# A change to a kernel

A Trainium2 kernel in raw Bass. Each change is traced through the code before it is run; then its result is given, and at the end why.

## The inputs

From the reference program:

~~~python
kernel_name = 'mk_pixart_seq_d2_seqx_r8_73e909'
~~~

The reference program's inputs, by name, type and shape:

~~~text
x: float32 [2, 512, 128]
ctx_1024: float32 [2, 77, 128]
cond_1024: float32 [2, 128]
L0_xcond_ln1_g: float32 [128]
L0_xcond_ln1_b: float32 [128]
L0_xcond_aff1_w: float32 [128, 256]
L0_xcond_aff1_b: float32 [256]
L0_xcond_ln2_g: float32 [128]
L0_xcond_ln2_b: float32 [128]
L0_xcond_aff2_w: float32 [128, 256]
L0_xcond_aff2_b: float32 [256]
L0_xcond_sa_qw: float32 [128, 128]
L0_xcond_sa_qb: float32 [128]
L0_xcond_sa_kw: float32 [128, 128]
L0_xcond_sa_kb: float32 [128]
L0_xcond_sa_vw: float32 [128, 128]
L0_xcond_sa_vb: float32 [128]
L0_xcond_sa_ow: float32 [128, 128]
L0_xcond_sa_ob: float32 [128]
L0_xcond_ca_qw: float32 [128, 128]
L0_xcond_ca_qb: float32 [128]
L0_xcond_ca_kw: float32 [128, 128]
L0_xcond_ca_kb: float32 [128]
L0_xcond_ca_vw: float32 [128, 128]
L0_xcond_ca_vb: float32 [128]
L0_xcond_ca_ow: float32 [128, 128]
L0_xcond_ca_ob: float32 [128]
L0_xcond_ffn_w1: float32 [128, 512]
L0_xcond_ffn_b1: float32 [512]
L0_xcond_ffn_w2: float32 [512, 128]
L0_xcond_ffn_b2: float32 [128]
L1_xcond_ln_gamma: float32 [128]
L1_xcond_ln_beta: float32 [128]
L1_xcond_Wq: float32 [128, 128]
L1_xcond_Wk: float32 [128, 128]
L1_xcond_Wv: float32 [128, 128]
L1_xcond_router_W: float32 [384, 3]
L1_xcond_router_b: float32 [3]
L1_xcond_e_w1: float32 [3, 384, 256]
L1_xcond_e_b1: float32 [3, 256]
L1_xcond_e_w2: float32 [3, 256, 128]
L1_xcond_e_b2: float32 [3, 128]
L1_xcond_gate_w1: float32 [384, 128]
L1_xcond_gate_b1: float32 [128]
L1_xcond_gate_w2: float32 [128, 128]
L1_xcond_gate_b2: float32 [128]
L1_xcond_out_w: float32 [128, 128]
L1_xcond_out_b: float32 [128]
~~~

## The kernel

This version passes the check below. Parts that the changes do not touch are left out, as marked.

~~~python
from contextlib import ExitStack
import concourse.bass as bass
from concourse import mybir
F32 = mybir.dt.float32
BF16 = mybir.dt.bfloat16
ALU = mybir.AluOpType
ACT = mybir.ActivationFunctionType
AX = mybir.AxisListType
B, L, D = 2, 512, 128
H, DH = 16, 8
LC = 77
DFF = 512
P = 128
QT = L // P
E, RH = 3, 256
RC = RH // P
NE = E * RC + 1
NF = DFF // P
EPS = 1e-5
SCALE = 1.0 / (DH ** 0.5)
SCALE1 = D ** -0.5
HEADS = 4
GROUPS = H // HEADS
PARTS = 3
Q_RUNS = [(0, 0, 3), (3, 1, 2), (5, 2, 1)]
K_RUNS = [(5, None, 1), (3, None, 2), (0, None, 3)]
STACK_DMAS = 16 * 3
STRIP_DMAS = 16 * 2
STACK = 6 * DH
STRIP = 64
VECTORS = [("ln1_g", 1), ("ln1_b", 1), ("aff1_b", 2), ("ln2_g", 1), ("ln2_b", 1), ("aff2_b", 2),
# ... lines 32 to 35 left out
EARLY = [("vec", sum(n for _, n in VECTORS)), ("aff1_w", 2 * D), ("sa_qw", D), ("sa_kw", D),
         ("sa_vw", D)]
LATE = [("ctxT", B * LC), ("ca_kw", D), ("ca_vw", D), ("Wk", D), ("WqT", D), ("Wv", D),
# ... lines 39 to 41 left out
def places(fields):
    at, out = 0, {}
    for name, n in fields:
        out[name] = at
        at += n
    return out, at
VEC_AT, _ = places(VECTORS)
EARLY_AT, EARLY_N = places(EARLY)
LATE_AT, LATE_N = places(LATE)
SELF, CROSS = 0, 1
TWO_ONES = 1 + 0x3F80 / 2 ** 23
EVENTS = (4 * QT, 4)
OPENING = 2
LEAD = 8
BLOCKS = [(kind, k) for k in range(H // 4) for kind in ("q", "k")]
BUILT = H // 4
FIRST = 4
K_SLOTS = (0, 1, 2, 0, 1, 0)
Q_SLOTS = (0, 0, 0, 1, 1, 2)
ROUND = (0, 1, "M", "M", 2, "V", 3, "M", "M")
WITH_V = ROUND.index("V")
RING = GROUPS
HIDDEN_RING = (3, 6)
CHUNKS = (NE - 1,) + tuple(range(NE - 1))
def plan():
    steps = []
# ... lines 68 to 72 left out
    def maxima(last_unit):
        if todo and units.index(todo[0][0]) < last_unit:
            u, e = todo.pop(0)
            steps.append(("maxima", u, e))
            if e == EVENTS[u[0]] - 1:
                steps.append(("split",) + u)
    def put(n, place, step):
        due.setdefault((n, place), []).append(step)
# ... lines 81 to 102 left out
    for n, step in ((3, "small_ln"), (4, "small_hidden"), (7, "small_router")):
# ... lines 104 to 107 left out
    for n, (unit, kt) in enumerate(rounds):
        kind, b, g = unit
        at = units.index(unit)
        last = kt == (QT if kind == SELF else 1) - 1
# ... lines 112 to 116 left out
            def group_maxima():
                for _ in range(EVENTS[CROSS]):
                    maxima(len(units))
# ... lines 120 to 147 left out
        if last and g % 2 == 1:
# ... lines 149 to 152 left out
            if r == 1:
# ... lines 154 to 156 left out
                if kind == SELF:
# ... lines 158 to 160 left out
                    if b == 0:
                        put(n + 7, len(ROUND) - 1, ("strips_q",))
        for place, token in enumerate(ROUND):
            for step in due.pop((n, place), []):
                if step[0] == "reach":
                    reach = step[1]
                else:
                    steps.append(step)
            if token == "M":
                maxima(reach)
            elif token == "V" and n and unit != (CROSS, 1, 0):
                steps.append(("values",) + rounds[n - 1] + (n - 1,))
            elif token == "V":
                pass
            else:
                steps.append(("scores", unit, kt, n, token))
                steps.append(("exps", unit, kt, n, token))
    steps += [("values",) + rounds[-1] + (len(rounds) - 1,), ("gather", CROSS, 1, 1)]
    steps += [("context", 0), ("natural", CROSS, 1, 1), ("hidden_x", 0, 0), ("normalise", CROSS, 1, 1)]
    steps += [("turn", CROSS, 1), ("hidden_x", 0, 1), ("context_probs", 0), ("project", CROSS, 1), ("residual", CROSS, 1)]
    steps += [("context_value", 0), ("norm", 0, 1), ("moments", 0, 1)]
    steps += [("hidden_ev", 0, 0), ("router", 0), ("hidden_ev", 0, 1)]
    steps += hidden(0, 2, 3)
    steps += [("centre", 0, 1), ("norm_back", 0, 1), ("router_probs", 0)]
    steps += hidden(0, 3, 4) + [("gate", 0)]
    steps += [("ffn1", 1, c) for c in range(NF)]
    steps += hidden(0, 4, 5) + [("expert", 0, 0)]
    steps += [("ffn2", 1, c) for c in range(NF)]
    steps += hidden(0, 5, 6) + [("tanh", 0), ("norm", 1, 1), ("moments", 1, 1)] + hidden(0, 6, 7)
    steps += [("expert", 0, 1), ("centre", 1, 1), ("expert", 0, 2), ("norm_back", 1, 1), ("context", 1), ("out", 0)]
    steps += [("hidden_x", 1, c) for c in range(3)] + [("context_probs", 1)]
    steps += [("hidden_x", 1, 3), ("context_value", 1), ("hidden_x", 1, 4), ("hidden_x", 1, 5)]
    steps += [("hidden_ev", 1, 0), ("router", 1), ("hidden_ev", 1, 1), ("hidden_ev", 1, 2), ("router_probs", 1)]
    steps += [("gate", 1), ("hidden_ev", 1, 3), ("expert", 1, 0), ("hidden_ev", 1, 4), ("tanh", 1), ("hidden_x", 1, 6)]
    steps += [("hidden_ev", 1, 5), ("expert", 1, 1), ("hidden_ev", 1, 6), ("expert", 1, 2), ("out", 1)]
    return steps
def hidden(b, first, end):
    return [(half, b, c) for c in range(first, end) for half in ("hidden_x", "hidden_ev")]
def counts(steps):
    seen, out = {}, []
    for s in steps:
        k = s[0]
        out.append(seen.get(k, 0))
        seen[k] = out[-1] + 1
    return out
def block_program(nc, x_nat, x_T, early, late, router_b, rows, out):
    steps = plan()
    nth = counts(steps)
    TURNS = {"mrows": "mT_out", "natural": "o_out", "turn": "oT_out", "project": "x_out",
             "queries": "rest_qx", "ctx_k": "kxf_out", "ctx_v": "v1_out", "small_ln": "ln_copied",
             "small_hidden": "hidden_copied", "small_router": "router_copied", "fold": "fold_out"}
    bank_reader, before = [], ("v_out", 2)
    for st, n in zip(steps, nth):
        bank_reader.append(before)
        if st == ("queries", 0):
            before = ("qxf_out", 1)
        elif st[0] in TURNS:
            before = (TURNS[st[0]], 1 if st[0] == "queries" else n + 1)
    event_at, ev = {}, 0
    for s in steps:
        if s[0] == "maxima":
            event_at[s[1:]] = ev
            ev += 1
        elif s[0] == "xblock" and s[1] % 2:
            event_at[s] = ev
            ev += 1
    norm_nth = {s[1:]: nth[i] for i, s in enumerate(steps) if s[0] == "norm"}
    residual_nth = {s[1:]: nth[i] for i, s in enumerate(steps) if s[0] == "residual"}
    ROUNDS = sum(s[0] == "scores" for s in steps) // HEADS
    CROSS_1 = ROUNDS - GROUPS
    split_nth = {s[1:]: nth[i] for i, s in enumerate(steps) if s[0] == "split"}
    mrows_nth = {s[1:]: nth[i] for i, s in enumerate(steps) if s[0] == "mrows"}
    queries_nth = {s[1]: nth[i] for i, s in enumerate(steps) if s[0] == "queries"}
    with ExitStack() as ctx:
        def sb(name, shape, dt=F32):
            return ctx.enter_context(nc.sbuf_tensor(name, shape, dt))
        def psum(name, shape, dt=F32):
            return ctx.enter_context(nc.psum_tensor(name, shape, dt))
        def sem(name):
            return ctx.enter_context(nc.semaphore(name))
        xn = sb("xn", [P, B * QT, D])
        xT = sb("xT", [P, B, L])
        w_early = sb("w_early", [P, EARLY_N])
# ... lines 244 to 259 left out
        QS = sb("QS", [P, B, H // 2, L], BF16)
        KS = sb("KS", [P, B, H // 2, L], BF16)
        QX = sb("QX", [P, B, H // 2, L], BF16)
        KX = sb("KX", [P, H // 2, B * LC], BF16)
# ... lines 264 to 273 left out
        VS = sb("VS", [P, B * QT, H, 32])
        VX = sb("VX", [LC, B, H, 32])
        PT = sb("PT", [P, 2, HEADS, L])
        negm = sb("negm", [P, RING, QT, 2, 2])
        mrest = sb("mrest", [P, RING, QT, 2, 2])
        mpart = sb("mpart", [P, RING, QT, 2, PARTS, 2], BF16)
        mT = sb("mT", [PARTS * HEADS, 2, L], BF16)
        U = sb("U", [P, 2, L])
        rden = sb("rden", [P, 2, QT, 8])
        O = sb("O", [P, QT, D])
        OT = sb("OT", [P, L])
        csa = sb("csa", [P, 2])
        kT1 = sb("kT1", [P, B * LC])
        kfold = sb("kfold", [P, B * LC])
        v1 = sb("v1", [LC, B, D])
        hbias = sb("hbias", [P, E * RC + 1, B])
        rbias = sb("rbias", [P, B, E])
        hT = VS[:, :, :, :].rearrange("p (b a) h c -> p b (a h c)", b=B).rearrange("p b (f t) -> p b f t", t=L)
        s1 = sb("s1", [P, B, QT, LC])
        mx1 = sb("mx1", [P, B, QT])
        sum1 = sb("sum1", [P, B, QT])
        rec1 = sb("rec1", [P, B, QT])
        p1T = sb("p1T", [LC, B, L])
        evT = sb("evT", [P, B, L])
        lg = sb("lg", [P, B, QT, E])
        rmx = sb("rmx", [P, B, QT])
        rsum = sb("rsum", [P, B, QT])
        rrec = sb("rrec", [P, B, QT])
        ehf = [w[:, :, :, :].rearrange("p b k t -> p (b k t)").bitcast(F32) for w in (QS, KS)]
        acc = PT[:, 0, 0:2, :]
        gT = PT[:, 0, 2:4, :]
        y = PT[:, 1, 0:2, :]
        S = psum("S", [P, 3, 512])
        ST = psum("ST", [P, 3, 512])
        UP = psum("UP", [P, 512])
        MB = psum("MB", [P, 512])
        MB16 = MB[:, :].bitcast(BF16)
        def bank(b, i):
            n = 4 * b + i
            if n < 4:
                return ST[:, n, :] if n < 3 else S[:, 2, :]
            return [S[:, 0, :], S[:, 1, :], UP[:, :], MB[:, :]][n - 4]
        def block_bank(n):
            if n < FIRST:
                return [ST[:, 2, :], S[:, 2, :], ST[:, 0, :], MB[:, :]][n]
            return [ST[:, 1, :], ST[:, 2, :], ST[:, 0, :]][(n - FIRST) % 3]
        def mlp_bank(b, c):
            return S[:, c % 2, :] if b == 0 else bank(b, c)
        def mlp_out_bank(b):
            return S[:, 0, :] if b == 0 else bank(b, 3)
        def eh(b, c):
            return ehf[b][:, c * L:(c + 1) * L]
        def norm_bank(site, b, i):
            return S[:, i, :] if (site, b) == (1, 0) else bank(b, i)
        def hidden_bank(b, c):
            if b == 0:
                return bank(0, c % HIDDEN_RING[0])
            return [bank(1, 0), bank(1, 1), bank(0, 2), bank(0, 3), bank(0, 0), bank(0, 1)][c % HIDDEN_RING[1]]
        def expert_bank(b, e):
            return [bank(0, 3), bank(0, 1), bank(0, 2)][e] if b == 0 else [bank(1, 3), bank(1, 1), bank(0, 2)][e]
        def gate_bank(b):
            return bank(0, 3) if b == 0 else bank(1, 2)
        scr_q = nc.dram_tensor("scr_q", [B + 1, 6, P, L], BF16, kind="Internal").ap()
        scr_k = nc.dram_tensor("scr_k", [B, 6, P, L], BF16, kind="Internal").ap()
        scr_kx = nc.dram_tensor("scr_kx", [6, P, B * LC], BF16, kind="Internal").ap()
        def ve(name, i=0, n=1):
            at = EARLY_AT["vec"] + VEC_AT[name] + i
            return w_early[:, at:at + n]
        def we(name, i=0, n=D):
            at = EARLY_AT[name] + i * D
            return w_early[:, at:at + n]
        def wl(name, i=0, n=D):
            at = LATE_AT[name] + i * D
            return w_late[:, at:at + n]
        names = """ld_x0 ld_x1 ld_early ld_qkv ld_xT ld_late ld_small ident16_set ident_set consts ones_set vs_set late_set zeros_set
            selq_zero selk_zero selq_set selk_set kones_set
            aff_ready aff_out stats_out rstd_in rstd_out bn_out normed_out normT_ready xnT_out0 xnT_out1
            q_ready k_ready v_ready q1_out k1_out v_out q2_out k2_out rest_q rest_k q3_out k3_out
            block_ready block_act block_dve qf_ready qf_out split1
            stack_q0 stack_k0 strips_0 stack_q1 stack_k1 stack_qx0 stack_kx strips_1_0 strips_1_1 strips_qx0_0 strips_qx0_1 xblock_ready xblock_act
            ctx_ready ctx_v_ready kxf_out split_x strips_kx vx_out kT1_out v1_out
            ln_ready hidden_ready router_ready ln_copied hidden_copied router_copied
            mod_step mod2_step mod2_out small_out
            s_ready max_out mp1 mp2 mparts mrows_ready mT_out mrows_in0 mrows_in1
            st_ready exp_out u_ready u_out nat_ready rden_out o_out turn_ready oT_out
            proj_ready x_out qx_ready qx1_out qxf_out split_qx rest_qx qx2_out qx3_out
            n_ready n_stats n_aggr n_var n_rstd n_normed nT_ready nT_out0 nT_out1
            f_ready f_out f2_ready x3_out l_s_ready l_max l_sub l_exp l_sum l_rec l_p l_pT l_pT_out
            l_ev l_ev_out r_ready r_lg r_mx r_sub r_exp r_sum r_rec r_p
            fold_ready fold_out x3_nat a0_step a0_out
            e_ready e_out gate_ready gate_sum gate_out expert_ready acc_step acc_out t_out y_out
            stored""".split()
        s = {n: sem(n) for n in names}
        block = ctx.enter_context(nc.Block())
        def stack(eng, scr, dense, runs, done, parts):
            for at, first, times in runs:
                name, n = parts[times - 1 if first is None else first]
                eng.wait_ge(s[name], n)
                if first is None:
                    src = dense[:, 0:times, :]
                else:
                    src = dense[:, first:first + 1, :].to_broadcast([P, times, dense.shape[2]])
                eng.dma_start(scr[at:at + times].rearrange("i p t -> p i t"), src).then_inc(done, 16)
        def strips(eng, dst, scr, done, k0=0, k1=H // 2):
            for q in range(2):
                src = scr[:, 64 * q:64 * q + 64, :].rearrange("i (d k) t -> i d k t", d=DH)
                eng.dma_start(dst[STRIP * q:STRIP * q + STACK, k0:k1, :].rearrange("p k t -> p (k t)"),
                              src[:, :, k0:k1, :].rearrange("i d k t -> i d (k t)")).then_inc(done, 16)
        @block.sync
        def _(sp):
            sp.dma_start(xn[:, 0:QT, :], x_nat[:, 0:QT, :]).then_inc(s["ld_x0"], 16)
            sp.dma_start(w_early[:, 0:EARLY_AT["sa_qw"]], early[:, 0:EARLY_AT["sa_qw"]]).then_inc(s["ld_early"], 16)
            sp.dma_start(w_early[:, EARLY_AT["sa_qw"]:], early[:, EARLY_AT["sa_qw"]:]).then_inc(s["ld_qkv"], 16)
            sp.dma_start(xn[:, QT:B * QT, :], x_nat[:, QT:B * QT, :]).then_inc(s["ld_x1"], 16)
            sp.dma_start(w_late[:, :], late).then_inc(s["ld_late"], 16)
            sp.dma_start(xT[:, :, :], x_T).then_inc(s["ld_xT"], 16)
            sp.dma_start(rb_row[:, :], router_b).then_inc(s["ld_small"], 16)
            sp.dma_start(wide_rows[:, :, :], rows).then_inc(s["ld_small"], 16)
            for i, step in enumerate(steps):
                if step[0] == "mrows":
                    kind, b, g = step[1:]
                    n = nth[i]
                    sp.wait_ge(s["mT_out"], n + 1)
                    dst = QS if kind == SELF else QX
                    for q in range(2):
                        row = STRIP * q + STACK
                        sp.dma_start(dst[row:row + PARTS, b, 2 * g:2 * g + 2, :],
                                     mT[2 * PARTS * q:2 * PARTS * (q + 1), n % 2, :]
                                     ).then_inc(s[f"mrows_in{n % 2}"], 16)
                elif step[0] == "stack1":
                    stack(sp, scr_q[1], part1[:, 0, :, :], Q_RUNS, s["stack_q1"], [("split1", x) for x in (1, 3, 4)])
                    stack(sp, scr_k[1], part1[:, 1, :, :], K_RUNS, s["stack_k1"], [("split1", x) for x in (5, 7, 8)])
                elif step[0] == "strips1":
                    k = step[1] * GROUPS
                    sp.wait_ge(s["stack_q1"], STACK_DMAS)
                    strips(sp, QS[:, 1, :, :], scr_q[1], s[f"strips_1_{step[1]}"], k, k + GROUPS)
                    sp.wait_ge(s["late_set"], 1)
                    sp.wait_ge(s["stack_k1"], STACK_DMAS)
                    strips(sp, KS[:, 1, :, :], scr_k[1], s[f"strips_1_{step[1]}"], k, k + GROUPS)
                elif step[0] == "stack_x":
                    stack(sp, scr_kx, partx[:, :, :], K_RUNS, s["stack_kx"], [("split_x", x) for x in (1, 3, 4)])
                elif step[0] == "strips_x":
                    sp.wait_ge(s["ones_set"], 2)
                    sp.wait_ge(s["stack_kx"], STACK_DMAS)
                    strips(sp, KX[:, :, :], scr_kx, s["strips_kx"])
            for b in range(B):
                for half in range(2):
                    sp.wait_ge(s["y_out"], 2 * b + half + 1)
                    sp.dma_start(out[b, half * L // 2:(half + 1) * L // 2, :].rearrange("(t p) d -> p t d", p=P),
                                 y[:, b, half * L // 2:(half + 1) * L // 2].rearrange("p (t d) -> p t d", d=D)
                                 ).then_inc(s["stored"], 16)
            sp.wait_ge(s["stored"], 2 * 16 * B)
        @block.gpsimd
        def _(pool):
            g = nc.gpsimd
            def select_ones(t, n, sem, pattern):
                pool.wait_ge(s["zeros_set"], n)
                g.affine_select(out=t, in_=t, compare_op=ALU.not_equal, fill=1.0, base=0, pattern=pattern,
                                channel_multiplier=1).then_inc(sem, 1)
# ... lines 433 to 438 left out
            def ones_columns(t, sem):
                v = t.rearrange("p a (r s j) c -> p (a r) s j c", s=2, j=HEADS)
                for sl in range(2):
                    g.memset(v[:, :, sl, :, 16 * sl + DH], 1.0).then_inc(sem, 1)
# ... lines 443 to 448 left out
            def parts_of(full, dense, sem, n):
                g.tensor_copy(dense[:, 0, :], full).then_inc(sem, 1)
                pool.wait_ge(sem, n + 1)
                g.tensor_tensor(full, full, dense[:, 0, :], ALU.subtract).then_inc(sem, 1)
                pool.wait_ge(sem, n + 2)
                g.tensor_copy(dense[:, 1, :], full).then_inc(sem, 1)
                pool.wait_ge(sem, n + 3)
                g.tensor_tensor(dense[:, 2, :], full, dense[:, 1, :], ALU.subtract).then_inc(sem, 1)
            for i, step in enumerate(steps):
# ... lines 458 to 509 left out
                elif step[0] == "small_router":
# ... lines 511 to 515 left out
                    g.tensor_scalar(lnA[:, 1, :], aff[:, 1, 0, :], ve("ln2_g"), None, ALU.mult)
                    g.tensor_scalar(lnB[:, 1, :], aff[:, 1, 0, :], ve("ln2_b"), None, ALU.mult).then_inc(s["mod2_step"], 1)
                    pool.wait_ge(s["mod2_step"], 2)
                    g.tensor_tensor(lnB[:, 1, :], lnB[:, 1, :], aff[:, 1, 1, :], ALU.add).then_inc(s["mod2_out"], 1)
                    at = 2 * B
                    g.tensor_tensor(csa[:, 0:1], smalls[:, at:at + 1], ve("sa_ob"), ALU.add)
# ... lines 522 to 535 left out
        def _(pe):
# ... lines 537 to 545 left out
            def warm():
                for _ in range(OPENING):
                    mm(UP[:, :], ident16[:, :], wide, start=True, stop=True)
            warm()
            def turn_in(b, dst):
                for t in range(QT):
                    pe.wait_ge(s["normed_out"], b * QT + t + 1)
                    last = nc.tensor.transpose(dst[:, t * P:(t + 1) * P], normed[:, b * QT + t, :], ident[:, :])
                last.then_inc(s["normT_ready"], 1)
            def project_v(b, dst):
                for t in range(QT):
                    last = mm(dst[:, t * P:(t + 1) * P], xnT[:, b, t * P:(t + 1) * P], we("sa_vw"), start=True, stop=True)
                last.then_inc(s["v_ready"], 1)
# ... lines 559 to 564 left out
            def block_part(n, p):
                kind, k = BLOCKS[n]
                sel, j = (selq, 0) if kind == "q" else (selk, 1)
                return mm(block_bank(n), sel[:, p, k, :], part[:, j, p, :], start=(p == 0), stop=(p == PARTS - 1))
# ... lines 569 to 571 left out
            for p, (qs, ks) in enumerate((("q1_out", "k1_out"), ("q2_out", "k2_out"), ("q3_out", "k3_out"))):
                for j, done in enumerate((qs, ks)):
                    pe.wait_ge(s[done], 1)
                    for n in range(j, FIRST, 2):
                        last = block_part(n, p)
# ... lines 577 to 656 left out
            for i, step in enumerate(steps):
# ... lines 658 to 675 left out
                elif kind == "xblock":
# ... lines 677 to 689 left out
                    for p, out in enumerate(("qx1_out", "qx2_out", "qx3_out")):
                        if k == 0:
                            pe.wait_ge(s[out], 1)
                        last = mm(dst, selq[:, p, k, :], part[:, 0, p, :], start=(p == 0), stop=(p == PARTS - 1))
                    last.then_inc(s[done], 1)
                elif kind == "turn_in":
                    turn_in(1, UP[:, :])
# ... lines 697 to 712 left out
                elif kind == "ctx_k":
                    pe.wait_ge(s["ld_late"], 16)
                    ctxT = wl("ctxT", 0, B * LC)
                    mm(MB[:, 0:B * LC], wl("ca_kw"), ctxT, start=True, stop=True)
                    mm(MB[:, B * LC:2 * B * LC], wl("Wk"), ctxT, start=True, stop=True).then_inc(s["ctx_ready"], 1)
                elif kind == "ctx_v":
                    for b in range(B):
# ... lines 720 to 723 left out
                elif kind == "small_ln":
# ... lines 725 to 730 left out
                    mm(MB[:, at:at + 1], wl("sa_ow"), ve("sa_vb"), start=True, stop=True)
                    mm(MB[:, at + 1:at + 2], wl("ca_ow"), ve("ca_vb"), start=True, stop=True).then_inc(s["ln_ready"], 1)
                elif kind == "small_hidden":
                    for c in range(E * RC + 1):
# ... lines 735 to 775 left out
                elif kind == "project":
                    pe.wait_ge(s["oT_out"], nth[i] + 1)
                    mm(MB[:, :], wl("sa_ow" if step[1] == SELF else "ca_ow"), OT[:, :], start=True, stop=True).then_inc(s["proj_ready"], 1)
                elif kind == "queries":
                    b = step[1]
                    pe.wait_ge(s["x_out"], b + 1)
                    mm(MB[:, :], wl("ca_qw"), xT[:, b, :], start=True, stop=True).then_inc(s["qx_ready"], 1)
                elif kind == "norm":
                    site, b = step[1:]
# ... lines 785 to 801 left out
                elif kind == "ffn1":
# ... lines 803 to 807 left out
                    elif b == 0 and c >= 2:
                        pe.wait_ge(s["f_out"], c - 1)
                    mm(mlp_bank(b, c), wl("ffn_w1", c), xnT[:, b, :], start=True, stop=True).then_inc(s["f_ready"], 1)
                elif kind == "ffn2":
                    b, c = step[1:]
                    pe.wait_ge(s["f_out"], NF * (b + 1) if c == 0 else NF * b + c + 1)
                    last = mm(mlp_out_bank(b), wl("ffn_w2", c), hT[:, b, c, :], start=(c == 0), stop=(c == NF - 1))
                    if c == NF - 1:
                        last.then_inc(s["f2_ready"], 1)
                elif kind == "context":
# ... lines 818 to 821 left out
                    for t in range(QT):
                        last = mm(bank(b, 2)[:, t * LC:(t + 1) * LC], xnT[:, b, t * P:(t + 1) * P],
                                  kfold[:, b * LC:(b + 1) * LC], start=True, stop=True)
                    last.then_inc(s["l_s_ready"], 1)
                elif kind == "context_probs":
                    b = step[1]
                    pe.wait_ge(s["l_p"], b + 1)
                    for t in range(QT):
                        last = nc.tensor.transpose(bank(b, 3)[0:LC, t * P:(t + 1) * P], s1[:, b, t, :], ident[:, :])
                    last.then_inc(s["l_pT"], 1)
                elif kind == "context_value":
                    b = step[1]
                    pe.wait_ge(s["l_pT_out"], b + 1)
                    mm(bank(b, 2), v1[:, b, :], p1T[:, b, :], start=True, stop=True).then_inc(s["l_ev"], 1)
                elif kind == "router":
                    b = step[1]
                    pe.wait_ge(s["l_ev_out"], b + 1)
                    for t in range(QT):
                        o = bank(b, 3)[:, t * E:(t + 1) * E]
                        mm(o, xnT[:, b, t * P:(t + 1) * P], router_w(w_late, 0), start=True, stop=False)
                        last = mm(o, evT[:, b, t * P:(t + 1) * P], router_w(w_late, 1), start=False, stop=True)
                    last.then_inc(s["r_ready"], 1)
                elif kind == "hidden_x":
                    b, at = step[1:]
                    if at >= HIDDEN_RING[b]:
                        pe.wait_ge(s["e_out"], b * NE + at - HIDDEN_RING[b] + 1)
                    elif b == 1 and at >= 2:
                        pe.wait_ge(*((s["acc_out"], 3), (s["acc_out"], 1), (s["e_out"], NE), (s["acc_out"], 2))[at - 2])
                    mm(hidden_bank(b, at), e_w1(wl, CHUNKS[at], 0), xnT[:, b, :], start=True, stop=False)
                elif kind == "hidden_ev":
                    b, at = step[1:]
                    pe.wait_ge(s["l_ev_out"], b + 1)
                    mm(hidden_bank(b, at), e_w1(wl, CHUNKS[at], 1), evT[:, b, :], start=False, stop=True).then_inc(s["e_ready"], 1)
                elif kind == "gate":
                    b = step[1]
                    pe.wait_ge(s["e_out"], b * NE + 1)
                    if b == 0:
                        pe.wait_ge(s["r_lg"], 1)
                    for t in range(QT):
                        last = mm(gate_bank(b)[:, t * D:(t + 1) * D], eh(b, NE - 1)[:, t * P:(t + 1) * P], wl("gate_w2"), start=True, stop=True)
                    last.then_inc(s["gate_ready"], 1)
                elif kind == "expert":
                    b, e = step[1:]
                    if e == 0:
                        pe.wait_ge(s["fold_out"], 3)
                        pe.wait_ge(*((s["gate_sum"], 1), (s["r_lg"], B))[b])
                    pe.wait_ge(s["e_out"], b * NE + CHUNKS.index(RC * e + RC - 1) + 1)
                    for t in range(QT):
                        for r in range(RC):
                            last = mm(expert_bank(b, e)[:, t * D:(t + 1) * D], eh(b, RC * e + r)[:, t * P:(t + 1) * P],
                                      wl("e_w2", RC * e + r), start=(r == 0), stop=(r == RC - 1))
                    last.then_inc(s["expert_ready"], 1)
        @block.scalar
        def _(act):
            a = nc.scalar.activation
            def first_part(ps, bias, dense, out_sem):
                a(dense, ps, ACT.Identity, bias=bias).then_inc(out_sem, 1)
            act.wait_ge(s["ident16_set"], 1)
            act.wait_ge(s["selk_zero"], 1)
            for slot, p in enumerate(K_SLOTS):
                nc.scalar.copy(slot_of(selk, p, slot), dense_columns(ident16)).then_inc(s["selk_set"], 1)
            act.wait_ge(s["ld_early"], 16)
            act.wait_ge(s["aff_out"], 1)
            act.wait_ge(s["normT_ready"], 1)
            a(xnT[:, 0, :], ST[:, 0, :], ACT.Identity, bias=lnB[:, 0, 0:1], scale=lnA[:, 0, 0:1]).then_inc(s["xnT_out0"], 1)
            def values_out(b, ps):
                act.wait_ge(s["v_ready"], b + 1)
                act.wait_ge(s["vs_set"], 3 * b + 3)
                dst = VS[:, b * QT:(b + 1) * QT, :, :].rearrange("p a (r s j) c -> p (a r) s j c", s=2, j=HEADS)
                src = ps.rearrange("p (ar s j d) -> p ar s j d", s=2, j=HEADS, d=DH)
                for sl in range(2):
                    nc.scalar.copy(dst[:, :, sl, :, 16 * sl:16 * sl + DH], src[:, :, sl, :, :]).then_inc(s["v_out"], 1)
            act.wait_ge(s["q_ready"], 1)
            first_part(S[:, 0, :], ve("sa_qb"), part[:, 0, 0, :], s["q1_out"])
            act.wait_ge(s["k_ready"], 1)
            first_part(S[:, 1, :], ve("sa_kb"), part[:, 1, 0, :], s["k1_out"])
            act.wait_ge(s["rest_q"], 1)
            nc.scalar.copy(part[:, 0, 1, :], rest[:, 0, :]).then_inc(s["q2_out"], 1)
            act.wait_ge(s["rest_k"], 1)
            nc.scalar.copy(part[:, 1, 1, :], rest[:, 1, :]).then_inc(s["k2_out"], 1)
            def block_out(n, ready):
                kind, k = BLOCKS[n]
                act.wait_ge(s["block_ready"], ready)
                if kind == "q":
                    a(QS[:, 0, k, :], block_bank(n), ACT.Identity).then_inc(s["block_act"], 1)
                else:
                    a(KS[:, 0, k, :], block_bank(n), ACT.Identity, bias=kones[:, :]).then_inc(s["block_act"], 1)
# ... lines 909 to 911 left out
            block_out(3, 4)
            for i, step in enumerate(steps):
                kind = step[0]
                if kind == "exps":
# ... lines 916 to 920 left out
                    act.wait_ge(s["st_ready"], k + 1)
                    a(PT[0:rows, n % 2, j, :], ST[0:rows, k % 3, :], ACT.Exp, scale=SCALE).then_inc(s["exp_out"], 1)
                elif kind == "block":
                    block_out(step[1], step[1] + 1)
# ... lines 925 to 1003 left out
                elif kind == "context_probs":
                    b = step[1]
                    act.wait_ge(s["l_pT"], b + 1)
                    nc.scalar.copy(p1T[:, b, :], bank(b, 3)[0:LC, :]).then_inc(s["l_pT_out"], 1)
                elif kind == "context_value":
                    b = step[1]
                    act.wait_ge(s["l_ev"], b + 1)
                    nc.scalar.copy(evT[:, b, :], bank(b, 2)).then_inc(s["l_ev_out"], 1)
                elif kind == "router":
                    b = step[1]
                    act.wait_ge(s["r_sub"], b + 1)
                    a(lg[:, b, :, :], lg[:, b, :, :], ACT.Exp).then_inc(s["r_exp"], 1)
                elif kind == "hidden_ev":
                    b, at = step[1:]
                    c = CHUNKS[at]
                    act.wait_ge(s["e_ready"], nth[i] + 1)
                    a(eh(b, c), hidden_bank(b, at), ACT.Silu, bias=hbias[:, c, b:b + 1]).then_inc(s["e_out"], 1)
                elif kind == "fold" and step[1] < 2:
                    at, n = 4 * step[1], min(4, E * RC - 4 * step[1]) * D
                    act.wait_ge(s["fold_ready"], step[1] + 1)
                    nc.scalar.copy(wl("e_w2", at, n), MB[:, 0:n]).then_inc(s["fold_out"], 1)
                elif kind == "moments" and step[1] == 1:
                    b = step[2]
                    act.wait_ge(s["n_stats"], nth[i] + 1)
                    nc.scalar.copy(xn[:, b * QT:(b + 1) * QT, :], norm_bank(1, b, 0).rearrange("p (t d) -> p t d", d=D)).then_inc(s["x3_nat"], 1)
                elif kind == "tanh":
                    b = step[1]
                    act.wait_ge(s["gate_sum"], b + 1)
                    a(gT[:, b, :], gT[:, b, :], ACT.Tanh, scale=0.5).then_inc(s["gate_out"], 1)
        @block.vector
        def _(dve):
# ... lines 1035 to 1040 left out
            v.tensor_reduce(kones[:, :], ident16[:, :].rearrange("p (q c) -> p q c", q=2)[:, :, STACK:STACK + PARTS],
                            AX.XY, ALU.add).then_inc(s["kones_set"], 1)
            def moments_in(b):
                dve.wait_ge(s[f"ld_x{b}"], 16)
                for t in range(b * QT, (b + 1) * QT):
                    v.bn_stats(stats[:, t, :], xn[:, t, :]).then_inc(s["bn_out"], 1)
                for t in range(b * QT, (b + 1) * QT):
                    dve.wait_ge(s["bn_out"], t + 1)
                    last = v.bn_aggr(mv[:, t, :], stats[:, t, :])
                last.then_inc(s["stats_out"], 1)
                dve.wait_ge(s["stats_out"], b + 1)
                v.tensor_scalar(rstd[:, b * QT:(b + 1) * QT], mv[:, b * QT:(b + 1) * QT, 1], EPS, None, ALU.add).then_inc(s["rstd_in"], 1)
            def normalise_in(b):
                dve.wait_ge(s["rstd_out"], b + 1)
                for t in range(b * QT, (b + 1) * QT):
                    v.tensor_scalar(normed[:, t, :], xn[:, t, :], mv[:, t, 0:1], rstd[:, t:t + 1],
                                    ALU.subtract, ALU.mult).then_inc(s["normed_out"], 1)
            moments_in(0)
            normalise_in(0)
# ... lines 1060 to 1062 left out
            def later_parts(ps, bias, dense, rem, n, outs):
                first, r, second, third = [s[x] for x in outs]
                dve.wait_ge(first, n)
                v.scalar_tensor_tensor(rem, ps, bias, dense[:, 0, :], ALU.add, ALU.subtract).then_inc(r, 1)
                dve.wait_ge(r, n)
                v.tensor_copy(dense[:, 1, :], rem).then_inc(second, 1)
                dve.wait_ge(second, n)
                v.tensor_tensor(dense[:, 2, :], rem, dense[:, 1, :], ALU.subtract).then_inc(third, 1)
            for j, (first, bias, r) in enumerate((("q1_out", "sa_qb", "rest_q"), ("k1_out", "sa_kb", "rest_k"))):
                dve.wait_ge(s[first], 1)
                v.scalar_tensor_tensor(rest[:, j, :], S[:, j, :], ve(bias), part[:, j, 0, :], ALU.add, ALU.subtract).then_inc(s[r], 1)
                if j == 0:
                    normalise_in(1)
# ... lines 1076 to 1079 left out
            dve.wait_ge(s["kones_set"], 1)
            v.tensor_scalar(KS[:, 0, 0, :], block_bank(1), kones[:, :], None, ALU.add).then_inc(s["block_dve"], 1)
            for i, step in enumerate(steps):
                kind = step[0]
# ... lines 1084 to 1115 left out
                elif kind == "residual":
# ... lines 1117 to 1119 left out
                    if n == 0:
                        dve.wait_ge(s["ld_xT"], 16)
                        dve.wait_ge(s["small_out"], 1)
                    v.scalar_tensor_tensor(xT[:, b, :], MB[:, :], csa[:, k:k + 1], xT[:, b, :], ALU.add, ALU.add).then_inc(s["x_out"], 1)
                elif step == ("rests", 1):
                    later_parts(MB[:, :], ve("ca_qb"), part[:, 0, :, :], rest[:, 0, :], 1,
                                ("qx1_out", "rest_qx", "qx2_out", "qx3_out"))
                elif kind == "moments":
# ... lines 1128 to 1137 left out
                    dve.wait_ge(s["n_aggr"], n + 1)
                    v.tensor_scalar(rstd[:, b * QT:(b + 1) * QT], mv[:, b * QT:(b + 1) * QT, 1], EPS, None, ALU.add).then_inc(s["n_var"], 1)
                elif kind == "centre":
                    site, b = step[1:]
                    dve.wait_ge(s["n_rstd"], norm_nth[site, b] + 1)
                    if site:
                        dve.wait_ge(s["x3_nat"], b + 1)
                    for t in range(QT):
                        k = b * QT + t
# ... lines 1147 to 1150 left out
                elif kind == "ffn2" and step[2] == NF - 1:
                    b = step[1]
                    dve.wait_ge(s["f2_ready"], b + 1)
                    v.scalar_tensor_tensor(xT[:, b, :], mlp_out_bank(b), ve("ffn_b2"), xT[:, b, :], ALU.add, ALU.add).then_inc(s["x3_out"], 1)
                elif kind == "context":
                    b = step[1]
                    sc = bank(b, 2)[:, 0:QT * LC].rearrange("p (t k) -> p t k", t=QT)
                    dve.wait_ge(s["l_s_ready"], b + 1)
                    v.tensor_reduce(mx1[:, b, :], sc, AX.X, ALU.max).then_inc(s["l_max"], 1)
                    dve.wait_ge(s["l_max"], b + 1)
                    v.tensor_tensor(s1[:, b, :, :], sc, mx1[:, b, :].unsqueeze(2).to_broadcast([P, QT, LC]), ALU.subtract).then_inc(s["l_sub"], 1)
                elif kind == "context_probs":
                    b = step[1]
                    dve.wait_ge(s["l_exp"], b + 1)
                    v.tensor_reduce(sum1[:, b, :], s1[:, b, :, :], AX.X, ALU.add).then_inc(s["l_sum"], 1)
                    dve.wait_ge(s["l_sum"], b + 1)
                    v.reciprocal(rec1[:, b, :], sum1[:, b, :]).then_inc(s["l_rec"], 1)
                    dve.wait_ge(s["l_rec"], b + 1)
                    v.tensor_tensor(s1[:, b, :, :], s1[:, b, :, :], rec1[:, b, :].unsqueeze(2).to_broadcast([P, QT, LC]), ALU.mult).then_inc(s["l_p"], 1)
                elif kind == "router":
                    b = step[1]
                    dve.wait_ge(s["r_ready"], b + 1)
                    v.tensor_tensor(lg[:, b, :, :], bank(b, 3)[:, 0:QT * E].rearrange("p (t e) -> p t e", t=QT),
                                    rbias[:, b, :].unsqueeze(1).to_broadcast([P, QT, E]), ALU.add).then_inc(s["r_lg"], 1)
                    dve.wait_ge(s["r_lg"], b + 1)
                    v.tensor_reduce(rmx[:, b, :], lg[:, b, :, :], AX.X, ALU.max).then_inc(s["r_mx"], 1)
                    dve.wait_ge(s["r_mx"], b + 1)
                    v.tensor_tensor(lg[:, b, :, :], lg[:, b, :, :], rmx[:, b, :].unsqueeze(2).to_broadcast([P, QT, E]), ALU.subtract).then_inc(s["r_sub"], 1)
                elif kind == "router_probs":
                    b = step[1]
                    dve.wait_ge(s["r_exp"], b + 1)
                    v.tensor_reduce(rsum[:, b, :], lg[:, b, :, :], AX.X, ALU.add).then_inc(s["r_sum"], 1)
                    dve.wait_ge(s["r_sum"], b + 1)
                    v.reciprocal(rrec[:, b, :], rsum[:, b, :]).then_inc(s["r_rec"], 1)
                    dve.wait_ge(s["r_rec"], b + 1)
                    v.tensor_tensor(lg[:, b, :, :], lg[:, b, :, :], rrec[:, b, :].unsqueeze(2).to_broadcast([P, QT, E]), ALU.mult).then_inc(s["r_p"], 1)
                    dve.wait_ge(s["r_p"], b + 1)
                    dve.wait_ge(s["fold_out"], 3)
                    for t in range(QT):
                        last = v.tensor_scalar(acc[:, b, t * D:(t + 1) * D], b2f[:, 0, :], lg[:, b, t, 0:1], None, ALU.mult)
                    last.then_inc(s["a0_step"], 1)
                    for e in range(1, E):
                        dve.wait_ge(s["a0_step"], 2 * b + e)
                        for t in range(QT):
                            at = acc[:, b, t * D:(t + 1) * D]
                            last = v.scalar_tensor_tensor(at, b2f[:, e, :], lg[:, b, t, e:e + 1], at, ALU.mult, ALU.add)
                        last.then_inc(s["a0_step" if e < E - 1 else "a0_out"], 1)
                elif kind == "fold" and step[1] == 2:
                    dve.wait_ge(s["fold_ready"], 3)
                    dve.wait_ge(s["ld_small"], 32)
                    v.tensor_tensor(b2f[:, :, :], MB[:, 0:E * D].rearrange("p (e d) -> p e d", e=E),
                                    wide_rows[:, 1, :].unsqueeze(1).to_broadcast([P, E, D]), ALU.add).then_inc(s["fold_out"], 1)
                elif kind == "gate":
                    b = step[1]
                    dve.wait_ge(s["gate_ready"], b + 1)
                    v.tensor_tensor(gT[:, b, :].rearrange("p (t d) -> p t d", d=D), gate_bank(b).rearrange("p (t d) -> p t d", d=D),
                                    wide_rows[:, 0, :].unsqueeze(1).to_broadcast([P, QT, D]), ALU.add).then_inc(s["gate_sum"], 1)
                elif kind == "expert":
                    b, e = step[1:]
                    dve.wait_ge(s["expert_ready"], b * E + e + 1)
                    dve.wait_ge(*((s["a0_out"], b + 1) if e == 0 else (s["acc_out"], b * E + e)))
                    for t in range(QT):
                        at = acc[:, b, t * D:(t + 1) * D]
                        last = v.scalar_tensor_tensor(at, expert_bank(b, e)[:, t * D:(t + 1) * D], lg[:, b, t, e:e + 1], at, ALU.mult, ALU.add)
                    last.then_inc(s["acc_out"], 1)
                elif kind == "out":
                    b = step[1]
                    dve.wait_ge(s["acc_out"], E * (b + 1))
                    dve.wait_ge(s["gate_out"], b + 1)
                    halves = [slice(h * L // 2, (h + 1) * L // 2) for h in range(2)]
                    for h in halves:
                        v.scalar_tensor_tensor(y[:, b, h], gT[:, b, h], 1.0, acc[:, b, h], ALU.add, ALU.mult).then_inc(s["t_out"], 1)
                    dve.wait_ge(s["x3_nat"], b + 1)
                    for n, h in enumerate(halves):
                        dve.wait_ge(s["t_out"], 2 * b + n + 1)
                        v.scalar_tensor_tensor(y[:, b, h].rearrange("p (t d) -> p t d", d=D), y[:, b, h].rearrange("p (t d) -> p t d", d=D),
                                               0.5, xn[:, b * QT + 2 * n:b * QT + 2 * n + 2, :], ALU.mult, ALU.add).then_inc(s["y_out"], 1)
def e_w1(wl, c, part):
    if c == E * RC:
        return wl("gate_w1", part)
    return wl("e_w1", (part * E + c // RC) * RC + c % RC)
def router_w(w_late, part):
    at = LATE_AT["router_W"] + part * E
    return w_late[:, at:at + E]
def slot_of(sel, p, slot):
    return sel[:, p, :, :].rearrange("p k (q c) -> p k q c", q=2)[:, :, :, slot * DH:(slot + 1) * DH]
def dense_columns(ident16):
    return ident16[:, :].rearrange("p (q d k) -> p k q d", q=2, d=DH)
def last_round(steps, gather):
    _, kind, b, r = gather
    return max(s[3] for s in steps if s[0] == "values" and s[1] == (kind, b, 2 * r + 1))
def modulation(dve, v, s, aff, lnA, lnB, ps, ve, site, bias, g, bb, out_sem):
    for i in range(2):
        last = v.tensor_scalar(aff[:, site, i, :], ps[:, B * i:B * i + B], ve(bias, i), None, ALU.add)
    last.then_inc(s["mod_step"], 1)
    dve.wait_ge(s["mod_step"], 2 * site + 1)
    v.tensor_scalar(lnA[:, site, :], aff[:, site, 0, :], ve(g), None, ALU.mult)
    v.tensor_scalar(lnB[:, site, :], aff[:, site, 0, :], ve(bb), None, ALU.mult).then_inc(s["mod_step"], 1)
    dve.wait_ge(s["mod_step"], 2 * site + 2)
    v.tensor_tensor(lnB[:, site, :], lnB[:, site, :], aff[:, site, 1, :], ALU.add).then_inc(out_sem, 1)
def kernel(**inputs):
    import numpy as np
# ... lines 1253 to 1262 left out
    def wide(w):
        n = w.shape[0] // P
        return w.reshape(n, P, -1).transpose(1, 0, 2).reshape(P, -1)
    vec = np.concatenate([(a["cond_1024"] if n == "cond" else a[n]).reshape(k, P).T for n, k in VECTORS], axis=1)
    late = dict(a, ctxT=a["ctx_1024"].reshape(B * LC, D).T, WqT=a["Wq"].T, ffn_w2=wide(a["ffn_w2"]),
                router_W=wide(a["router_W"]), gate_w1=wide(a["gate_w1"]),
                e_w1=a["e_w1"].reshape(E, 3, P, RH).transpose(2, 1, 0, 3).reshape(P, -1),
                e_w2=a["e_w2"].reshape(E * RH, D).T)
    feeds = {
        "x_nat": a["x"].reshape(B * QT, P, D).transpose(1, 0, 2),
# ... lines 1273 to 1280 left out
    args = [nc.dram_tensor(k, v.shape, mybir.dt.from_np(v.dtype), kind="ExternalInput").ap() for k, v in feeds.items()]
    out = nc.dram_tensor("out_T", (B, L, D), F32, kind="ExternalOutput").ap()
# ... lines 1283 to 1286 left out
~~~

## The check

Each version is built for the chip and then run in the instruction-level simulator with its race detector on. The run must end, and the outputs must be finite and agree with the reference within bounds. A version can fail by a data race, a semaphore race, a deadlock, NaN or inf, wrong values, a read of memory that it has not written, or a refusal by the build. The simulator fills memory that was never written with NaN and refuses most reads of bytes that still belong to an earlier tile. The race detector takes semaphore waits and drains, with what follows from them, as order. Queue order serves between TensorE's matmuls and transposes, except in the row-tile case below; on another engine it does not order a compute instruction's write after an earlier compute instruction's read, whatever the distance. It also counts as data races, when nothing orders them, two engines on one PSUM bank and 32-partition quadrant, reads included; two matmuls from different row tiles of one tiling mode into one bank and quadrant; and two Pool instructions in which different Q7 cores both read or both write the same 16 partitions, the cores being counted from each operand's start partition. A wait on an engine's compute instruction covers its earlier compute instructions. Most reads of SBUF or PSUM bytes last written under another tensor's name are refused, padding included.

## Change 1, to the kernel above

~~~diff
--- before.py
+++ after.py
@@ -191,8 +191,8 @@
     steps += [("hidden_x", 1, c) for c in range(3)] + [("context_probs", 1)]
     steps += [("hidden_x", 1, 3), ("context_value", 1), ("hidden_x", 1, 4), ("hidden_x", 1, 5)]
     steps += [("hidden_ev", 1, 0), ("router", 1), ("hidden_ev", 1, 1), ("hidden_ev", 1, 2), ("router_probs", 1)]
-    steps += [("gate", 1), ("hidden_ev", 1, 3), ("expert", 1, 0), ("hidden_ev", 1, 4), ("tanh", 1), ("hidden_x", 1, 6)]
-    steps += [("hidden_ev", 1, 5), ("expert", 1, 1), ("hidden_ev", 1, 6), ("expert", 1, 2), ("out", 1)]
+    steps += [("gate", 1), ("hidden_ev", 1, 3), ("expert", 1, 0), ("tanh", 1), ("hidden_ev", 1, 4), ("hidden_x", 1, 6)]
+    steps += [("shares",), ("hidden_ev", 1, 5), ("hidden_ev", 1, 6), ("last_expert", 1), ("last_expert", 2)]
     return steps
 def hidden(b, first, end):
     return [(half, b, c) for c in range(first, end) for half in ("hidden_x", "hidden_ev")]
@@ -303,6 +303,7 @@
         acc = PT[:, 0, 0:2, :]
         gT = PT[:, 0, 2:4, :]
         y = PT[:, 1, 0:2, :]
+        share = PT[:, 1, 2:4, :]
         S = psum("S", [P, 3, 512])
         ST = psum("ST", [P, 3, 512])
         UP = psum("UP", [P, 512])
@@ -331,6 +332,8 @@
             return [bank(1, 0), bank(1, 1), bank(0, 2), bank(0, 3), bank(0, 0), bank(0, 1)][c % HIDDEN_RING[1]]
         def expert_bank(b, e):
             return [bank(0, 3), bank(0, 1), bank(0, 2)][e] if b == 0 else [bank(1, 3), bank(1, 1), bank(0, 2)][e]
+        def last_bank(e, t):
+            return [bank(0, 3), bank(0, 0)][e - 1] if t // 2 else expert_bank(1, e)
         def gate_bank(b):
             return bank(0, 3) if b == 0 else bank(1, 2)
         scr_q = nc.dram_tensor("scr_q", [B + 1, 6, P, L], BF16, kind="Internal").ap()
@@ -361,7 +364,7 @@
             f_ready f_out f2_ready x3_out l_s_ready l_max l_sub l_exp l_sum l_rec l_p l_pT l_pT_out
             l_ev l_ev_out r_ready r_lg r_mx r_sub r_exp r_sum r_rec r_p
             fold_ready fold_out x3_nat a0_step a0_out
-            e_ready e_out gate_ready gate_sum gate_out expert_ready acc_step acc_out t_out y_out
+            e_ready e_out gate_ready gate_sum gate_out expert_ready close_step acc_out t_out y_out
             stored""".split()
         s = {n: sem(n) for n in names}
         block = ctx.enter_context(nc.Block())
@@ -871,6 +874,15 @@
                             last = mm(expert_bank(b, e)[:, t * D:(t + 1) * D], eh(b, RC * e + r)[:, t * P:(t + 1) * P],
                                       wl("e_w2", RC * e + r), start=(r == 0), stop=(r == RC - 1))
                     last.then_inc(s["expert_ready"], 1)
+                elif kind == "last_expert":
+                    e = step[1]
+                    pe.wait_ge(s["e_out"], NE + CHUNKS.index(RC * e + RC - 1) + 1)
+                    for t in range(QT):
+                        for r in range(RC):
+                            last = mm(last_bank(e, t)[:, t * D:(t + 1) * D], eh(1, RC * e + r)[:, t * P:(t + 1) * P],
+                                      wl("e_w2", RC * e + r), start=(r == 0), stop=(r == RC - 1))
+                        if t % 2:
+                            last.then_inc(s["expert_ready"], 1)
         @block.scalar
         def _(act):
             a = nc.scalar.activation
@@ -1213,6 +1225,30 @@
                         at = acc[:, b, t * D:(t + 1) * D]
                         last = v.scalar_tensor_tensor(at, expert_bank(b, e)[:, t * D:(t + 1) * D], lg[:, b, t, e:e + 1], at, ALU.mult, ALU.add)
                     last.then_inc(s["acc_out"], 1)
+                elif kind == "shares":
+                    dve.wait_ge(s["gate_out"], B)
+                    v.tensor_scalar(gT[:, 1, :], gT[:, 1, :], 1.0, 0.5, ALU.add, ALU.mult).then_inc(s["close_step"], 1)
+                    dve.wait_ge(s["close_step"], 1)
+                    dve.wait_ge(s["acc_out"], E + 1)
+                    v.tensor_tensor(y[:, 1, :], gT[:, 1, :], acc[:, 1, :], ALU.mult).then_inc(s["close_step"], 1)
+                    for e in range(1, E):
+                        v.tensor_tensor(share[:, e - 1, :].rearrange("p (t d) -> p t d", d=D), gT[:, 1, :].rearrange("p (t d) -> p t d", d=D),
+                                        lg[:, 1, :, e].unsqueeze(2).to_broadcast([P, QT, D]), ALU.mult).then_inc(s["close_step"], 1)
+                    dve.wait_ge(s["close_step"], 2)
+                    dve.wait_ge(s["x3_nat"], B)
+                    v.tensor_tensor(y[:, 1, :].rearrange("p (t d) -> p t d", d=D), y[:, 1, :].rearrange("p (t d) -> p t d", d=D),
+                                    xn[:, QT:B * QT, :], ALU.add).then_inc(s["close_step"], 1)
+                elif kind == "last_expert":
+                    e = step[1]
+                    halves = [slice(h * L // 2, (h + 1) * L // 2) for h in range(2)]
+                    dve.wait_ge(s["close_step"], E - 1 + e)
+                    done = E + 2 + 4 * (e - 1)
+                    for n, h in enumerate(halves):
+                        dve.wait_ge(s["expert_ready"], E + 2 * e + n)
+                        v.tensor_tensor(share[:, e - 1, h], share[:, e - 1, h], last_bank(e, 2 * n)[:, h], ALU.mult).then_inc(s["close_step"], 1)
+                    for n, h in enumerate(halves):
+                        dve.wait_ge(s["close_step"], done + n + 1)
+                        v.tensor_tensor(y[:, 1, h], y[:, 1, h], share[:, e - 1, h], ALU.add).then_inc(s["close_step" if e == 1 else "y_out"], 1)
                 elif kind == "out":
                     b = step[1]
                     dve.wait_ge(s["acc_out"], E * (b + 1))
~~~

### Trace

1. The hunks in order.
 - Plan tail: `tanh` for b=1 moves ahead of `hidden_ev` 4. `expert` 1 and 2 and `out` for b=1 give way to `("shares",)` and two `last_expert` steps.
 - `share = PT[:, 1, 2:4, :]`: a new view in SBUF.
 - `last_bank(e, t)`: PSUM banks for the last two experts.
 - Semaphore names: `acc_step` becomes `close_step`.
 - TensorE branch `last_expert`: two `expert_ready` increments per expert.
 - Vector branches `shares` and `last_expert`: gT, y, share, lg, xn, `close_step` and `y_out`.

2. Plan order and deadlock. ScalarE now meets `tanh` after `hidden_ev` 3 and waits `gate_sum` ≥ 2. Vector gives that in `gate` 1, after `router_probs` 1, which needs `r_exp` 2 from ScalarE's earlier `router` step. `gate_ready` 2 comes from TensorE's `gate` 1, which needs `e_out` ≥ 8, the first `hidden_ev` of b=1. None of these depends on `hidden_ev` 4. Vector's `expert` 0 needs TensorE's `e_out` ≥ 7+2+1 = 10, that is `hidden_ev` 2, also ahead of `tanh` on ScalarE. `shares` then waits `gate_out` ≥ 2, given by that `tanh`. No cycle. The `hidden_ev` steps keep their order, so `nth[i] + 1` on `e_ready` keeps its meaning.

3. Banks. For b=1, `bank(1, 0..3)` = S0, S1, UP, MB; `bank(0, 0..3)` = ST0, ST1, ST2, S2. Hidden positions 0 to 6 use S0, S1, ST2, S2, ST0, ST1, S0. `last_bank(1, ·)` is S1 for t=0,1 and S2 for t=2,3; `last_bank(2, ·)` is ST2, then ST0. Can a matmul overwrite a hidden result that ScalarE still reads?
 - Expert 1 waits `e_out` ≥ 7 + CHUNKS.index(3) + 1. CHUNKS is (6,0,1,2,3,4,5), so the index is 4 and the value 12: positions 0 to 4 have been read. S1 (position 1) and S2 (position 3) are free.
 - Expert 2 waits 7+6+1 = 14, so all are read; ST2 (position 2) and ST0 (position 4) are free.
 - While expert 1 runs, ScalarE may still read ST1 and S0 for positions 5 and 6. Neither is written.
 Earlier Vector reads of S2 and ST2 for b=0 were covered by the `acc_out` waits in `hidden_x` at positions 3 and 2.

4. Operands of those matmuls. Expert 1 reads `eh(1, 2)` and `eh(1, 3)`, produced at positions 3 and 4 and covered by 12. Expert 2 reads chunks 4 and 5, at positions 5 and 6, covered by 14. Each t has its own start/stop pair over r=0,1. The second t's `start` clears the bank's written bits, not the first t's finished data, as the Trainium skill's PSUM page states, and the first group is closed by then.

5. PSUM between TensorE and Vector. `expert_ready` stands at 3 after b=0 and at 4 after `expert` 0 of b=1. Increments at t=1 and t=3 give 5 and 6 for e=1, 7 and 8 for e=2. Vector waits `E + 2 * e + n`: 5, 6, 7, 8. Matches. At 5 Vector reads S1 while TensorE writes S2; at 6 it reads S2 while TensorE is at ST2; at 7 it reads ST2 while TensorE writes ST0. No bank is shared at any time. The first read takes columns 0:256, which are t=0 and t=1; the second takes 256:512.

6. `close_step`, counted on Vector alone. In `shares`: gT → 1, y product → 2, share[0] → 3, share[1] → 4, y plus xn → 5. In `last_expert` 1: the entry wait is 3−1+1 = 3, so share[0] is written. `done` = 5; the two products give 6 and 7. The adds wait 6 and 7, which also cover the y write at 5, and raise to 8 and 9. In `last_expert` 2: the entry wait is 4, so share[1] is written; `done` = 9; products give 10 and 11; the adds wait 10 and 11, which cover the y adds at 8 and 9, and raise `y_out`. Every value is met by one engine's increments in order, so no semaphore race.

7. Same-engine hazards, since queue order does not protect a write after a read here.
 - In-place gT: earlier writer `tanh`, closed by `gate_out` 2. The gT readers follow `close_step` 1.
 - y product: acc is read after `acc_out` ≥ 4 = 3 + 1, the `expert` 0 increment of b=1.
 - y plus xn: waits 2 for y, and `x3_nat` 2 for xn rows 4 to 7.
 - y adds of e=1 follow the read-modify at 5; those of e=2 follow 8 and 9.
 - lg[:, 1]: last written at `r_p`, on which Vector itself waited at 2. Nothing writes it afterwards.

8. Does anything still use PT[:, 1, 2:4] when `share` is first written? ScalarE writes it in `exps` and TensorE reads it in the attention steps (`values` is left out). Before `shares` Vector has waited `expert_ready` ≥ 4 from TensorE and `gate_out` ≥ 2 from ScalarE, both far later instructions of those engines, and such a wait covers earlier ones. The bytes stay under the tensor PT. acc and gT are in PT[:, 0], y in PT[:, 1, 0:2]; all disjoint. Vector writes each share half in full, on 128 partitions, before reading it.

9. Operand legality. `tensor_scalar(..., 1.0, 0.5, ALU.add, ALU.mult)` is the two-operation form already used in `normalise_in`. `lg[:, 1, :, e].unsqueeze(2).to_broadcast([P, QT, D])` is [128, 4, 128], matching the rearranged gT and share. The products with `last_bank` take one PSUM input and one SBUF input; the Trainium skill's PSUM page permits one PSUM tensor input for VectorE. All operands start at partition 0. No space is added.

10. Values. gT holds tanh(x/2); (gT+1)·0.5 is the gate g. y = g·acc₀ + xn + Σ g·p_e·expert_e for e=1,2, where acc₀ holds the biases and expert 0. That equals the old 0.5·(gT+1)·acc + xn up to rounding.

11. Output. `("out", 0)` raises `y_out` to 1 and 2, and `t_out` is now used only there at 1 and 2. `last_expert` 2 raises 3 and 4, and sync waits `2 * b + half + 1` = 3, 4. The first half's store reads columns 0:256 while Vector writes 256:512; disjoint. `acc_out` ends at 4, and no printed wait asks for more once `("out", 1)` is gone. No printed line uses `acc_step`; the left-out ones cannot be seen.

12. Weighing. No count, bank or hazard disagreed. The riskiest new access is TensorE's write of S2 and ST0 while ScalarE still has hidden chunks to read; it is closed by `pe.wait_ge(s["e_out"], NE + CHUNKS.index(RC * e + RC - 1) + 1)`. The forecast is a pass, with a small remainder for the left-out lines.

Verdict before the run: it passes the check (chance of passing: 93 in 100).

### Result

The version passed the check.

## Why change 1 passed

A near version failed with a data race:

~~~text
PsumBankConflict: PSUM bank conflict (core 0): DVE READ(S) and the earlier PE WRITE(S) both use PSUM bank 1, partitions 0-31, and nothing orders them: the earlier instruction is PE instruction #969 and engine DVE is only synchronized with PE instructions through #965.
Prior Instruction I-2343 :  PE Matmult out=[dt.float32@S_set+896:[[1536, 128], [1, 128]]] in=[dt.float32@w_late_set+5155:[[6179, 128], [1, 128]], dt.float32@KS_set+1920:[[4096, 128], [1, 128]]] start_tensor_calc=False stop_tensor_calc=True tile_size=(128, 128) tile_position=(0, 0)  update:S[expert_ready]++1
[cut]
~~~

From that version to this one:

~~~diff
--- before.py
+++ after.py
@@ -334,5 +334,5 @@
             return [bank(0, 3), bank(0, 1), bank(0, 2)][e] if b == 0 else [bank(1, 3), bank(1, 1), bank(0, 2)][e]
         def last_bank(e, t):
-            return bank(0, 0) if (e, t // 2) == (2, 1) else expert_bank(1, e)
+            return [bank(0, 3), bank(0, 0)][e - 1] if t // 2 else expert_bank(1, e)
         def gate_bank(b):
             return bank(0, 3) if b == 0 else bank(1, 2)
~~~

The change lets Vector start on half of an expert's result while TensorE still computes the other half. `if t % 2:` raises `expert_ready` after t=1 and t=3, and Vector's `dve.wait_ge(s["expert_ready"], E + 2 * e + n)` releases its first read at 5, the t=1 increment of e=1. TensorE may then still be writing t=2 and t=3. This is safe only if those go to another PSUM bank.

`return [bank(0, 3), bank(0, 0)][e - 1] if t // 2 else expert_bank(1, e)` does that: e=1 uses S1 then S2, e=2 uses ST2 then ST0.

In the near version only (2, 1) moved, so e=1 kept both halves in S1. Its message shows this: the PE write at `S_set+896` is S bank 1, column 384, that is t=3, and it carries the `expert_ready` update. Vector was synchronized only through #965; four matmuls later is #969, the t=3, r=1 one. Disjoint columns do not help, because the check counts two engines on one bank and quadrant as a race, and the Trainium skill's PSUM page states the same for the chip.

The other new hazard, reusing S2 and ST0 after ScalarE's hidden reads, is closed by the `e_out` waits 12 and 14.

The trace in hindsight. The forecast was right. Step 5 decided it: counts 5 to 8 against S1, S2, ST2, ST0, with no bank shared by TensorE and Vector. Step 12 ranked the reuse of S2 and ST0 after ScalarE's reads as the riskiest access; the near version's run shows a failure at the half-bank split of step 5 instead, which the trace had also closed. The result settles the doubt in steps 8 and 11 about left-out lines as far as this run goes: no unseen use of PT or `acc_step` broke the build or the run.

To carry over. When a consumer is released after half of a PSUM result, check that the half still being written is in another bank, since disjoint columns of one bank still conflict between two engines.
